# A change to a kernel

A Trainium2 kernel in raw Bass. Each change is traced through the code before it is run; then its result is given, and at the end why.

## The kernel

This version passes the check below. Lines that stand in the diff are not repeated here, as marked.

~~~python
from contextlib import ExitStack
import numpy as np
import concourse.bass as bass
from concourse import mybir
ALU = mybir.AluOpType
ACT = mybir.ActivationFunctionType
AX = mybir.AxisListType
F32 = mybir.dt.float32
F32R = mybir.dt.float32r
I32 = mybir.dt.int32
U32 = mybir.dt.uint32
P = 128
B = 512
# ... lines 14 to 27 stand in the diff
FR = F + 1
QUADS = 4
T0 = 7
DUOS = [[0, 1], [2, 3], [4, 5], [6]]
ND = len(DUOS)
G = 5
T1 = G * QUADS
SPREAD = [0, 3]
WIDE = [1, 2, 4]
SPREAD_FROM = [0, 4, 32, 12]
WIDE_FROM = [[8, 16], [28, 35], [20, 24]]
WHOLE = 2
VT = (G - 1) * QUADS
VG = G - 1
# ... lines 42 to 47 stand in the diff
    return n // G * VG + n % G + (n % G < WHOLE)
def slot1(g):
    return QUADS * (VG if g == WHOLE else g - (g > WHOLE))
def rows_of(f):
    return [2 * QUADS * (f - STEP * q) + 2 * q for q in range(QUADS) if 0 <= f - STEP * q < 2 * STEP]
def pairs():
    order = [(f, f) for f in range(F)] + [(i, j) for i in range(F) for j in range(i + 1, F)]
    return [order[P * t:P * t + P] for t in range(T0)]
def build(nc, ids, base, table, select, w0a, w0b, mix, w1, wt1, bt1, wt2, bt2, wt3, dense, out):
    with ExitStack() as ctx:
        def sb(name, shape, dt=F32):
            return ctx.enter_context(nc.sbuf_tensor(name, shape, dt))
        def ps(name, shape):
# ... lines 61 to 71 stand in the diff
        w0 = sb("w0", [P, T0, P])
        mix_sb = sb("mix_sb", [P, T0, F])
        w1_sb = sb("w1_sb", [P, T1, P])
        w1_hi = sb("w1_hi", [P, VT, P], F32R)
        w1_lo = sb("w1_lo", [P, VT, P], F32R)
        squares = sb("squares", [P, RING0, 2, N])
        z = sb("z", [P, RING, QUADS, N])
        z_hi = sb("z_hi", [P, RING, QUADS, N], F32R)
        z_lo = sb("z_lo", [P, RING, QUADS, N], F32R)
        staging = z[:, :, :, :].rearrange("p r a n -> p (r a n)")
        select_in = staging[:, 0:(T0 + len(SPREAD)) * P]
        w0b_sb = staging[:, (T0 + len(SPREAD)) * P:(2 * T0 + len(SPREAD)) * P]
        h = sb("h", [P, 2, N])
        direct = sb("direct", [HALF, N])
        cur1 = sb("cur1", [P, N])
        feat_a = sb("feat_a", [P, B])
        feat_b = sb("feat_b", [HALF + DENSE, B])
        wt1a_sb = sb("wt1a_sb", [P, M1])
        wt1b_sb = sb("wt1b_sb", [HALF + DENSE, M1])
        wt2_sb = sb("wt2_sb", [P, M1 // P, M2])
        wt3_sb = sb("wt3_sb", [P, M2 // P])
        bt1_sb = sb("bt1_sb", [P, M1 // P])
        bt2_sb = sb("bt2_sb", [P, M2 // P])
        y_sb = sb("y_sb", [1, B])
        spread = ps("spread", [P, QUADS, N])
# ... lines 97 to 108 stand in the diff
        mix_in = sem("mix_in")
        w1_in = sem("w1_in")
        mlp_in = sem("mlp_in")
        rows_ready = sem("rows_ready")
        select_ready = sem("select_ready")
        w0_ready = sem("w0_ready")
        mixed = sem("mixed")
        w1_hi_ready = sem("w1_hi_ready")
        w1_lo_ready = sem("w1_lo_ready")
        gathered = [sem(f"gathered_{b}") for b in range(BUFS)]
        found_hi_done = sem("found_hi_done")
        found_lo_done = sem("found_lo_done")
        rows_out = [sem(f"rows_out_{b}") for b in range(BUFS)]
        placed = [sem(f"placed_{b}") for b in range(BUFS)]
        filler_in = sem("filler_in")
        wide_in = [sem(f"wide_in_{i}") for i in range(len(WIDE))]
        summed = sem("summed")
        squared = sem("squared")
        contracted0 = sem("contracted0")
        h_ready = sem("h_ready")
        evicted0 = sem("evicted0")
        reduced0 = sem("reduced0")
        spread_done = sem("spread_done")
        multiplied = sem("multiplied")
        hi_done = sem("hi_done")
        lo_done = sem("lo_done")
        contracted1_hi = sem("contracted1_hi")
        contracted1 = sem("contracted1")
        evicted1 = sem("evicted1")
        reduced1 = sem("reduced1")
        hid1_done = sem("hid1_done")
        hid1_relu = sem("hid1_relu")
        hid2_done = sem("hid2_done")
        hid2_relu = sem("hid2_relu")
        y_done = sem("y_done")
        y_ready = sem("y_ready")
# ... lines 145 to 175 stand in the diff
                    sp.wait_ge(multiplied, G * (c - BUFS + 1))
                lay_out(c)
                if c >= BUFS:
                    sp.wait_ge(spread_done, len(SPREAD) * (c - BUFS + 1))
# ... lines 180 to 204 stand in the diff
        @block.gpsimd
        def _(pool):
            pool.wait_ge(rows_ready, 1)
# ... lines 208 to 254 stand in the diff
                    act.wait_ge(contracted1, G * CHUNKS - 2)
                act.wait_ge(hid1_done, m + 1 + (M1 // P if batch == late else 0))
                nc.scalar.activation(hid1[m][:, batch], hid1_acc[m][:, batch], ACT.Relu,
                                     bias=bt1_sb[:, m:m + 1]).then_inc(hid1_relu, 1)
            def hid2_act(m, batch):
                act.wait_ge(hid2_done, m + 1 + (M2 // P if batch == late else 0))
                nc.scalar.activation(hid2[m][:, batch], hid2_acc[m][:, batch], ACT.Relu,
# ... lines 262 to 304 stand in the diff
            hid2_act(0, early)
            evict1(CHUNKS - 1)
            hid2_act(1, early)
            for m in range(M1 // P):
                hid1_act(m, late)
            for m in range(M2 // P):
                hid2_act(m, late)
            act.wait_ge(y_done, 2)
            nc.scalar.activation(y_sb[:, :], y_acc, ACT.Copy).then_inc(y_ready, 1)
# ... lines 314 to 371 stand in the diff
                    if n + 1 < G * CHUNKS:
                        multiply(n + 1)
                    if is_v(n):
# ... lines 375 to 399 stand in the diff
                for _ in range(count):
                    nc.tensor.matmul(acc[:, :], select_sb[:, 0, :],
# ... lines 402 to 451 stand in the diff
                cols = slice(m * P, m * P + P)
                if m == 0 and batch == early:
                    pe.wait_ge(mlp_in, 16 * 8)
                    pe.wait_ge(reduced0, CHUNKS)
                    pe.wait_ge(reduced1, CHUNKS - 1)
                    pe.wait_ge(squared, ND * CHUNKS)
# ... lines 458 to 464 stand in the diff
                                 start=True, stop=False)
                nc.tensor.matmul(hid1_acc[m][:, batch], wt1a_sb[:, cols], feat_a[:, batch],
                                 start=False, stop=True).then_inc(hid1_done, 1)
            def hid2_of(m, batch):
                if batch == late:
                    pe.wait_ge(hid2_relu, m + 1)
                for k in range(M1 // P):
                    if m == 0:
                        pe.wait_ge(hid1_relu, k + 1 + (M1 // P if batch == late else 0))
                    last = nc.tensor.matmul(hid2_acc[m][:, batch], wt2_sb[:, k, m * P:m * P + P], hid1[k][:, batch],
                                            start=(k == 0), stop=(k == M1 // P - 1))
                last.then_inc(hid2_done, 1)
            def y_of(batch):
                for k in range(M2 // P):
                    pe.wait_ge(hid2_relu, k + 1 + (M2 // P if batch == late else 0))
# ... lines 480 to 493 stand in the diff
            for d in range(ND):
# ... lines 495 to 531 stand in the diff
            pe.wait_ge(reduced1, CHUNKS)
            for m in range(M1 // P):
                hid1_of(m, late)
            y_of(early)
            for m in range(M2 // P):
                hid2_of(m, late)
            y_of(late)
# ... lines 539 to 550 stand in the diff
    mix = np.zeros((T0 * P, F), np.float32)
    for t, tile_pairs in enumerate(pairs()):
        for r, (i, j) in enumerate(tile_pairs, HALF if t == T0 - 1 else 0):
            w0a[t * P + r] = from_w0[i, j]
            if i != j:
                w0b[t * P + r] = from_w0[j, i]
            for f in (i, j):
                row = rows_of(f)[0]
                select[row:row + 2, t, r] = 1.0
                mix[t * P + r, f] = -1.0 if i != j else 2.0
    w1 = np.zeros((P, T1, P), np.float32)
    from_w1 = np.asarray(inputs["L0_rec_W1"]).reshape(F, HALF, P)
    for i, g in enumerate(SPREAD):
        for q in range(QUADS):
            for a in range(2):
                f = SPREAD_FROM[q] + 2 * i + a
                row = [r for r in rows_of(f) if r // 32 == q][0]
                select[row:row + 2, T0 + i, HALF * a:HALF * a + HALF] = 1.0
                w1[HALF * a:HALF * a + HALF, slot1(g) + q] = from_w1[f]
    spread_fields = {SPREAD_FROM[q] + k for q in range(QUADS) for k in range(2 * len(SPREAD))}
    for i, g in enumerate(WIDE):
        for a in range(2):
            for k in range(QUADS):
                f = WIDE_FROM[i][a] + k
                if f not in spread_fields:
                    w1[HALF * a:HALF * a + HALF, slot1(g) + k] = from_w1[f]
# ... lines 577 to 584 stand in the diff
        "w0b": by_tile(w0b).reshape(P, T0 * P),
        "mix": by_tile(mix),
        "w1": w1,
        "wt1": np.asarray(inputs["W_top1"]),
        "bt1": np.ascontiguousarray(np.asarray(inputs["b_top1"]).reshape(M1 // P, P).T),
        "wt2": np.ascontiguousarray(np.asarray(inputs["W_top2"]).reshape(M1 // P, P, M2).transpose(1, 0, 2)),
        "bt2": np.ascontiguousarray(np.asarray(inputs["b_top2"]).reshape(M2 // P, P).T),
        "wt3": np.ascontiguousarray(np.asarray(inputs["W_top3"]).reshape(M2 // P, P).T),
        "dense": np.ascontiguousarray(np.asarray(inputs["dense_ctx"]).T),
    }
def kernel(**inputs):
    import concourse.bacc as bacc
    from concourse.bass_utils import run_bass_kernel_spmd
    nc = bacc.Bacc("TRN2", target_bir_lowering=False, num_devices=1)
    arrays, args = {}, []
    for name, a in layout(inputs).items():
        arrays[f"in_{name}_dram"] = a
        args.append(nc.dram_tensor(f"in_{name}_dram", a.shape, mybir.dt.from_np(a.dtype), kind="ExternalInput").ap())
    args.append(nc.dram_tensor("out_0_dram", (1, B), F32, kind="ExternalOutput").ap())
    build(nc, *args)
    got = run_bass_kernel_spmd(nc, [arrays], core_ids=[0]).results[0]["out_0_dram"]
    return got.reshape(B, 1)
~~~

## The check

Each version is built for the chip and then run in the instruction-level simulator with its race detector on. The run must end, and the outputs must be finite and agree with the reference within bounds. A version can fail by a data race, a semaphore race, a deadlock, NaN or inf, wrong values, a read of memory that it has not written, or a refusal by the build. The simulator fills memory that was never written with NaN and refuses most reads of bytes that still belong to an earlier tile.

## Change 1, to the kernel above

~~~diff
--- before.py
+++ after.py
@@ -14,14 +14,15 @@
 F = 39
 D = 16
 HALF = 64
-CB = 32
-N = CB * D
-CHUNKS = B // CB
-SETS = 3
-GP = SETS * F
-SLOTS = -(-CB // SETS)
-GW = SLOTS * D
-SET_COLS = [GW, GW, N - 2 * GW]
+SIZES = [16, 16] + [32] * 15
+CHUNKS = len(SIZES)
+START = [sum(SIZES[:c]) for c in range(CHUNKS)]
+WIDTH = [size * D for size in SIZES]
+N = max(WIDTH)
+GP = 125
+SLOTS = [-(-F * size // GP) for size in SIZES]
+SLOT0 = [sum(SLOTS[:c]) for c in range(CHUNKS)]
+GW = max(SLOTS) * D
 DENSE = 16
 M1, M2 = 512, 256
 STEP = 8
@@ -42,6 +43,7 @@
 RING = 3
 RING0 = 2
 BUFS = 3
+LATE = range(1, 7)
 def is_v(n):
     return n % G != WHOLE
 def v_count(n):
@@ -61,11 +63,11 @@
             return ctx.enter_context(nc.psum_tensor(name, shape, F32))
         def sem(name):
             return ctx.enter_context(nc.semaphore(name))
-        ids_sb = sb("ids_sb", [GP, CHUNKS * SLOTS], I32)
-        base_sb = sb("base_sb", [GP, 1])
-        rows_sb = sb("rows_sb", [GP, CHUNKS * SLOTS], U32)
+        ids_sb = sb("ids_sb", [GP, sum(SLOTS)], I32)
+        base_sb = sb("base_sb", [GP, sum(SLOTS)], I32)
+        rows_sb = sb("rows_sb", [GP, sum(SLOTS)], U32)
         found = sb("found", [GP, BUFS, 3, GW])
-        x_rows = nc.dram_tensor("x_rows", (BUFS, 3, FR, N), F32, kind="Internal")
+        x_rows = nc.dram_tensor("x_rows", (BUFS, 3, FR * N), F32, kind="Internal")
         x_wide = sb("x_wide", [P, len(WIDE), QUADS * N])
         x_parts = sb("x_parts", [P, BUFS, N], F32R)
         select_sb = sb("select_sb", [P, T0 + len(SPREAD), P], F32R)
@@ -97,12 +99,12 @@
         sums = ps("sums", [P, 2, N])
         acc0 = ps("acc0", [P, N])
         acc1 = ps("acc1", [P, N])
-        hid1 = [z[:, 2, m, :] for m in range(M1 // P)]
-        hid2 = [z[:, 0, m, :] for m in range(M2 // P)]
+        hid1 = [z[:, 1, m, :] for m in range(M1 // P)]
+        hid2 = [z[:, 2, m, :] for m in range(M2 // P)]
         hid1_acc = [sums[:, 0, :], sums[:, 1, :], acc0[:, :], spread[:, 0, :]]
         hid2_acc = [spread[:, 1 + m, :] for m in range(M2 // P)]
         y_acc = spread[0:1, 3, :]
-        early, late = slice(0, B - CB), slice(B - CB, B)
+        early, late = slice(0, START[-1]), slice(START[-1], B)
         ids_in = sem("ids_in")
         select_in_done = sem("select_in_done")
         w0_in = sem("w0_in")
@@ -145,31 +147,33 @@
         out_done = sem("out_done")
         def uses(c):
             return c // BUFS + 1
+        def gathers(c):
+            return sum(SLOTS[c % BUFS:c + 1:BUFS])
         block = ctx.enter_context(nc.Block())
         @block.sync
         def _(sp):
             def lay_out(c):
-                b = c % BUFS
+                b, w = c % BUFS, SLOTS[c] * D
                 sp.wait_ge(found_lo_done, c + 1)
-                for s, w in enumerate(SET_COLS):
-                    start = x_rows[b, 0, 0, GW * s:GW * s + 1]
-                    sp.dma_start(bass.AP(start.tensor, start.offset, [[N, F], [FR * N, 3], [1, w]]),
-                                 found[F * s:F * s + F, b, :, 0:w]).then_inc(rows_out[b], 16)
+                start = x_rows[b, 0, 0:1]
+                sp.dma_start(bass.AP(start.tensor, start.offset, [[w, GP], [FR * N, 3], [1, w]]),
+                             found[:, b, :, 0:w]).then_inc(rows_out[b], 16)
             def place(c):
-                b = c % BUFS
-                sp.wait_ge(rows_out[b], 16 * SETS * uses(c))
+                b, w = c % BUFS, WIDTH[c]
+                sp.wait_ge(rows_out[b], 16 * uses(c))
                 for half in range(2):
-                    start = x_rows[b, half, 0, 0:1]
-                    sp.dma_start(x_parts[half:P:2, b, :].bitcast(F32),
-                                 bass.AP(start.tensor, start.offset, [[N, 2 * STEP], [STEP * N, QUADS], [1, N]])
+                    start = x_rows[b, half, 0:1]
+                    sp.dma_start(x_parts[half:P:2, b, 0:w].bitcast(F32),
+                                 bass.AP(start.tensor, start.offset, [[w, 2 * STEP], [STEP * w, QUADS], [1, w]])
                                  ).then_inc(placed[b], 16)
             def widen(c, i):
+                w = WIDTH[c]
                 if c:
                     sp.wait_ge(multiplied, G * (c - 1) + WIDE[i] + 1)
                 for a, f in enumerate(WIDE_FROM[i]):
-                    sp.dma_start(x_wide[HALF * a:HALF * a + HALF, i, :],
-                                 x_rows[c % BUFS, 2, f:f + QUADS, :].rearrange("f n -> (f n)").unsqueeze(0)
-                                 .to_broadcast([HALF, QUADS * N])).then_inc(wide_in[i], 16)
+                    sp.dma_start(x_wide[HALF * a:HALF * a + HALF, i, 0:QUADS * w],
+                                 x_rows[c % BUFS, 2, f * w:(f + QUADS) * w].unsqueeze(0)
+                                 .to_broadcast([HALF, QUADS * w])).then_inc(wide_in[i], 16)
             def bring(c):
                 if c >= BUFS:
                     sp.wait_ge(placed[c % BUFS], 32 * uses(c - BUFS))
@@ -180,25 +184,28 @@
                     sp.wait_ge(summed, ND * (c - BUFS + 1))
                 place(c)
             sp.dma_start(ids_sb[:, :], ids).then_inc(ids_in, 16)
-            sp.dma_start(w1_sb[:, :, :], w1).then_inc(w1_in, 16)
-            for dst, src in ((wt1a_sb[:, :], wt1[HALF:HALF + P, :]),
-                             (wt1b_sb[0:HALF, :], wt1[0:HALF, :]),
-                             (wt1b_sb[HALF:, :], wt1[HALF + P:, :]),
-                             (wt2_sb[:, :, :], wt2), (wt3_sb[:, :], wt3), (bt1_sb[:, :], bt1),
-                             (bt2_sb[:, :], bt2), (feat_b[HALF:, :], dense)):
-                sp.dma_start(dst, src).then_inc(mlp_in, 16)
-            sp.wait_ge(filler_in, 16)
+            sp.dma_start(w0[:, :, :], w0a).then_inc(w0_in, 16)
+            sp.dma_start(mix_sb[:, :, :], mix).then_inc(mix_in, 16)
+            sp.wait_ge(filler_in, 32)
             bring(0)
-            widen(0, 0)
-            widen(0, 1)
+            for i in range(len(WIDE)):
+                widen(0, i)
             bring(1)
-            widen(0, 2)
-            bring(2)
             for c in range(CHUNKS - 1):
-                for i in range(len(WIDE)):
-                    widen(c + 1, i)
-                if c + BUFS < CHUNKS:
-                    bring(c + BUFS)
+                widen(c + 1, 0)
+                widen(c + 1, 1)
+                if c + 2 < CHUNKS and c + 2 not in LATE:
+                    bring(c + 2)
+                widen(c + 1, 2)
+                if c + 2 < CHUNKS and c + 2 in LATE:
+                    bring(c + 2)
+                if c == 2:
+                    for dst, src in ((wt1a_sb[:, :], wt1[HALF:HALF + P, :]),
+                                     (wt1b_sb[0:HALF, :], wt1[0:HALF, :]),
+                                     (wt1b_sb[HALF:, :], wt1[HALF + P:, :]),
+                                     (wt2_sb[:, :, :], wt2), (wt3_sb[:, :], wt3), (bt1_sb[:, :], bt1),
+                                     (bt2_sb[:, :], bt2), (feat_b[HALF:, :], dense)):
+                        sp.dma_start(dst, src).then_inc(mlp_in, 16)
             sp.wait_ge(y_ready, 1)
             sp.dma_start(out, y_sb[:, :]).then_inc(out_done, 16)
             sp.wait_ge(out_done, 16)
@@ -208,47 +215,52 @@
             for c in range(CHUNKS):
                 b = c % BUFS
                 if c >= BUFS:
-                    pool.wait_ge(rows_out[b], 16 * SETS * uses(c - BUFS))
-                for s in range(SLOTS):
+                    pool.wait_ge(rows_out[b], 16 * uses(c - BUFS))
+                for s in range(SLOTS[c]):
+                    i = SLOT0[c] + s
                     pool.indirect_dma_start(
                         out=found[:, b, 2, s * D:s * D + D], out_offset=None, in_=table,
-                        in_offset=bass.IndirectOffsetOnAxis(ap=rows_sb[:, c * SLOTS + s:c * SLOTS + s + 1], axis=0)
+                        in_offset=bass.IndirectOffsetOnAxis(ap=rows_sb[:, i:i + 1], axis=0)
                     ).then_inc(gathered[b], 16)
         @block.scalar
         def _(act):
             def split(c):
-                b = c % BUFS
-                act.wait_ge(gathered[b], 16 * SLOTS * uses(c))
-                nc.scalar.activation(found[:, b, 0, :].bitcast(F32R), found[:, b, 2, :],
+                b, w = c % BUFS, SLOTS[c] * D
+                act.wait_ge(gathered[b], 16 * gathers(c))
+                nc.scalar.activation(found[:, b, 0, 0:w].bitcast(F32R), found[:, b, 2, 0:w],
                                      ACT.Copy).then_inc(found_hi_done, 1)
             def square(q):
-                n = len(DUOS[q % ND])
+                w, n = WIDTH[q // ND], len(DUOS[q % ND])
                 rows = slice(0, P) if n == 2 else slice(HALF, P)
                 act.wait_ge(summed, q + 1)
                 if q >= RING0:
                     act.wait_ge(contracted0, q - RING0 + 1)
-                nc.scalar.activation(squares[rows, q % RING0, 0:n, :], sums[rows, 0:n, :], ACT.Square).then_inc(squared, 1)
+                nc.scalar.activation(squares[rows, q % RING0, 0:n, 0:w], sums[rows, 0:n, 0:w],
+                                     ACT.Square).then_inc(squared, 1)
             def evict0(c):
-                par = c % 2
+                par, w = c % 2, WIDTH[c]
                 act.wait_ge(contracted0, ND * (c + 1))
                 if c >= 2:
                     act.wait_ge(multiplied, G * (c - 1))
-                nc.scalar.activation(h[0:HALF, par, :], acc0[0:HALF, :], ACT.Relu, scale=0.5).then_inc(h_ready, 1)
-                nc.scalar.activation(h[HALF:P, par, :], acc0[0:HALF, :], ACT.Relu, scale=0.5).then_inc(h_ready, 1)
+                nc.scalar.activation(h[0:HALF, par, 0:w], acc0[0:HALF, 0:w], ACT.Relu, scale=0.5).then_inc(h_ready, 1)
+                nc.scalar.activation(h[HALF:P, par, 0:w], acc0[0:HALF, 0:w], ACT.Relu, scale=0.5).then_inc(h_ready, 1)
                 if c:
                     act.wait_ge(reduced0, c)
-                nc.scalar.activation(direct[:, :], acc0[HALF:P, :], ACT.Relu, scale=0.5).then_inc(evicted0, 1)
+                nc.scalar.activation(direct[:, 0:w], acc0[HALF:P, 0:w], ACT.Relu, scale=0.5).then_inc(evicted0, 1)
             def evict1(c):
+                w = WIDTH[c]
                 act.wait_ge(contracted1, G * (c + 1))
                 if c:
                     act.wait_ge(reduced1, c)
-                nc.scalar.activation(cur1[:, :], acc1[:, :], ACT.Relu).then_inc(evicted1, 1)
+                nc.scalar.activation(cur1[:, 0:w], acc1[:, 0:w], ACT.Relu).then_inc(evicted1, 1)
             def high_part(n):
                 act.wait_ge(multiplied, n + 1)
                 if n >= RING and is_v(n - RING):
                     act.wait_ge(lo_done, v_count(n - RING))
                     act.wait_ge(contracted1_hi, v_count(n - RING))
-                nc.scalar.activation(z_hi[:, n % RING], z[:, n % RING], ACT.Copy).then_inc(hi_done, 1)
+                w = WIDTH[n // G]
+                nc.scalar.activation(z_hi[:, n % RING, :, 0:w], z[:, n % RING, :, 0:w],
+                                     ACT.Copy).then_inc(hi_done, 1)
             def hid1_act(m, batch):
                 if m == 0 and batch == early:
                     act.wait_ge(mlp_in, 16 * 8)
@@ -262,43 +274,54 @@
                                      bias=bt2_sb[:, m:m + 1]).then_inc(hid2_relu, 1)
             act.dma_start(base_sb[:, :], base).then_inc(ids_in, 16)
             act.dma_start(select_in, select).then_inc(select_in_done, 16)
-            filler = x_rows[0, 0, F, 0:1]
-            act.dma_start(bass.AP(filler.tensor, filler.offset, [[3 * FR * N, BUFS], [FR * N, 2], [1, N]]),
-                          select[0:2 * BUFS, 0:N].rearrange("(b h) n -> b h n", h=2)).then_inc(filler_in, 16)
-            act.dma_start(w0[:, :, :], w0a).then_inc(w0_in, 16)
+            filler = x_rows[0, 0, 0:1]
+            for w, count in ((N, BUFS), (WIDTH[0], 2)):
+                act.dma_start(bass.AP(filler.tensor, filler.offset + F * w, [[3 * FR * N, count], [FR * N, 2], [1, w]]),
+                              select[0:2 * count, 0:w].rearrange("(b h) n -> b h n", h=2)).then_inc(filler_in, 16)
             act.dma_start(w0b_sb, w0b).then_inc(w0_in, 16)
-            act.dma_start(mix_sb[:, :, :], mix).then_inc(mix_in, 16)
+            act.dma_start(w1_sb[:, :, :], w1).then_inc(w1_in, 16)
             act.wait_ge(select_in_done, 16)
             nc.scalar.activation(select_sb[:, :, :].rearrange("p t m -> p (t m)"), select_in,
                                  ACT.Copy).then_inc(select_ready, 1)
+            split(0)
             act.wait_ge(w1_in, 16)
             nc.scalar.activation(w1_hi[:, :, :], w1_sb[:, 0:VT, :], ACT.Copy).then_inc(w1_hi_ready, 1)
-            split(0)
             for d in range(ND):
                 square(d)
+            split(1)
             evict0(0)
-            split(1)
             high_part(0)
-            high_part(1)
-            square(ND)
-            square(ND + 1)
             for c in range(CHUNKS):
+                nxt = ND * (c + 1)
                 for g in range(G):
                     n = G * c + g
                     if g == 0 and c:
                         evict1(c - 1)
-                    if g < 2 and c + 1 < CHUNKS:
-                        square(ND * (c + 1) + 2 + g)
-                    if g > 2 and c + 2 < CHUNKS:
-                        square(ND * (c + 2) + g - 3)
-                    if 0 < n < G * CHUNKS - 1 and is_v(n + 1):
+                    if c == 1:
+                        if g == 0:
+                            split(2)
+                        if g == 3:
+                            square(nxt)
+                        if g == 4:
+                            square(nxt + 1)
+                    elif c + 1 in LATE:
+                        if g < ND:
+                            square(nxt + g)
+                    elif c + 1 < CHUNKS and 1 + g < ND:
+                        square(nxt + 1 + g)
+                    if g == G - 1 and c + 2 < CHUNKS and c + 2 not in LATE:
+                        square(nxt + ND)
+                    if n == 2 * G - 1:
+                        square(nxt + 2)
+                        square(nxt + 3)
+                        evict0(2)
+                        split(3)
+                    if n + 1 < G * CHUNKS and is_v(n + 1):
                         high_part(n + 1)
-                    if g == 2 and c + 1 < CHUNKS:
+                    if c != 1 and g == (3 if c + 1 in LATE else 2) and c + 1 < CHUNKS:
                         evict0(c + 1)
-                    if n == 1:
-                        split(2)
-                    if g == G - 1 and c + BUFS < CHUNKS:
-                        split(c + BUFS)
+                    if c > 1 and c + 2 < CHUNKS and g == (G - 1 if c + 2 in LATE else 2):
+                        split(c + 2)
                     if c == CHUNKS - 1 and g > 2:
                         for m in [[0, 1], [2, 3]][g - 3]:
                             hid1_act(m, early)
@@ -314,58 +337,59 @@
         @block.vector
         def _(dve):
             def split(c):
-                b = c % BUFS
+                b, w = c % BUFS, SLOTS[c] * D
                 dve.wait_ge(found_hi_done, c + 1)
-                nc.vector.tensor_tensor(found[:, b, 1, :].bitcast(F32R), found[:, b, 2, :], found[:, b, 0, :],
+                nc.vector.tensor_tensor(found[:, b, 1, 0:w].bitcast(F32R), found[:, b, 2, 0:w], found[:, b, 0, 0:w],
                                         ALU.subtract).then_inc(found_lo_done, 1)
             def multiply(n):
                 c, g = n // G, n % G
+                w = WIDTH[c]
                 if g == 0:
                     dve.wait_ge(h_ready, 2 * (c + 1))
                 if g in SPREAD:
                     dve.wait_ge(spread_done, len(SPREAD) * c + SPREAD.index(g) + 1)
-                    x = spread[:, :, :]
+                    x = spread[:, :, 0:w]
                 else:
                     dve.wait_ge(wide_in[WIDE.index(g)], 32 * (c + 1))
-                    x = x_wide[:, WIDE.index(g), :].rearrange("p (t n) -> p t n", n=N)
+                    x = x_wide[:, WIDE.index(g), 0:QUADS * w].rearrange("p (t n) -> p t n", n=w)
                 if n >= RING and is_v(n - RING):
                     dve.wait_ge(lo_done, v_count(n - RING))
                 elif n >= RING:
                     dve.wait_ge(contracted1, n - RING + 1)
-                nc.vector.tensor_tensor(z[:, n % RING], x,
-                                        h[:, c % 2, :].unsqueeze(1).to_broadcast([P, QUADS, N]),
+                nc.vector.tensor_tensor(z[:, n % RING, :, 0:w], x,
+                                        h[:, c % 2, 0:w].unsqueeze(1).to_broadcast([P, QUADS, w]),
                                         ALU.mult).then_inc(multiplied, 1)
             def low_part(n):
                 dve.wait_ge(hi_done, v_count(n))
                 if n >= RING and is_v(n - RING):
                     dve.wait_ge(contracted1, n - RING + 1)
-                nc.vector.tensor_tensor(z_lo[:, n % RING], z[:, n % RING], z_hi[:, n % RING],
+                w = WIDTH[n // G]
+                nc.vector.tensor_tensor(z_lo[:, n % RING, :, 0:w], z[:, n % RING, :, 0:w], z_hi[:, n % RING, :, 0:w],
                                         ALU.subtract).then_inc(lo_done, 1)
             def reduce0(c):
                 dve.wait_ge(evicted0, c + 1)
-                nc.vector.tensor_reduce(feat_b[0:HALF, c * CB:c * CB + CB],
-                                        direct[:, :].rearrange("p (b d) -> p b d", d=D), AX.X,
+                nc.vector.tensor_reduce(feat_b[0:HALF, START[c]:START[c] + SIZES[c]],
+                                        direct[:, 0:WIDTH[c]].rearrange("p (b d) -> p b d", d=D), AX.X,
                                         ALU.add).then_inc(reduced0, 1)
             def reduce1(c):
                 dve.wait_ge(evicted1, c + 1)
-                nc.vector.tensor_reduce(feat_a[:, c * CB:c * CB + CB],
-                                        cur1[:, :].rearrange("p (b d) -> p b d", d=D), AX.X,
+                nc.vector.tensor_reduce(feat_a[:, START[c]:START[c] + SIZES[c]],
+                                        cur1[:, 0:WIDTH[c]].rearrange("p (b d) -> p b d", d=D), AX.X,
                                         ALU.add).then_inc(reduced1, 1)
             dve.wait_ge(ids_in, 32)
-            nc.vector.tensor_scalar(rows_sb[:, :], ids_sb[:, :], base_sb[:, 0:1], None,
-                                    ALU.add).then_inc(rows_ready, 1)
+            nc.vector.tensor_tensor(rows_sb[:, :], ids_sb[:, :], base_sb[:, :], ALU.add).then_inc(rows_ready, 1)
+            split(0)
             dve.wait_ge(w0_in, 32)
             nc.vector.tensor_tensor(w0[:, :, :], w0[:, :, :], w0b_sb.rearrange("p (t m) -> p t m", m=P),
                                     ALU.add).then_inc(w0_ready, 1)
             dve.wait_ge(mixed, 1)
             nc.vector.tensor_copy(w0[0:F, 0, :], acc1[0:F, 0:P]).then_inc(w0_ready, 1)
-            split(0)
             dve.wait_ge(w1_hi_ready, 1)
             nc.vector.tensor_tensor(w1_lo[:, :, :], w1_sb[:, 0:VT, :], w1_hi[:, :, :],
                                     ALU.subtract).then_inc(w1_lo_ready, 1)
+            split(1)
             dve.wait_ge(select_ready, 1)
             multiply(0)
-            split(1)
             for c in range(CHUNKS):
                 for g in range(G):
                     n = G * c + g
@@ -375,25 +399,28 @@
                         low_part(n)
                     if n == 0:
                         reduce0(0)
-                    if n == 1:
+                    if n == G:
                         split(2)
+                    if n == 2 * G - 1:
+                        split(3)
                     if g == 1 and c:
                         reduce1(c - 1)
                     if g == G - 1 and c + 1 < CHUNKS:
                         reduce0(c + 1)
-                    if g == G - 1 and c + BUFS < CHUNKS:
-                        split(c + BUFS)
+                    if c > 1 and c + 2 < CHUNKS and g == (G - 1 if c + 2 in LATE else 2):
+                        split(c + 2)
             reduce1(CHUNKS - 1)
         @block.tensor
         def _(pe):
             def add_up(q):
                 c = q // ND
+                w = WIDTH[c]
                 if q % ND == 0:
                     pe.wait_ge(placed[c % BUFS], 32 * uses(c))
                 if q:
                     pe.wait_ge(squared, q)
                 for a, t in enumerate(DUOS[q % ND]):
-                    last = nc.tensor.matmul(sums[:, a, :], select_sb[:, t, :], x_parts[:, c % BUFS, :],
+                    last = nc.tensor.matmul(sums[:, a, 0:w], select_sb[:, t, :], x_parts[:, c % BUFS, 0:w],
                                             start=True, stop=True)
                 last.then_inc(summed, 1)
             def keep_busy(acc, count):
@@ -402,50 +429,53 @@
                                      select_sb[:, 0:N // P, :].rearrange("p t m -> p (t m)"), start=True, stop=True)
             def contract0(q):
                 c, d = q // ND, q % ND
+                w = WIDTH[c]
                 if d == 0 and c:
                     pe.wait_ge(evicted0, c)
                 pe.wait_ge(squared, q + 1)
                 rows = slice(0, P) if d < ND - 1 else slice(HALF, P)
                 for a, t in enumerate(DUOS[d]):
-                    last = nc.tensor.matmul(acc0[:, :], w0[rows, t, :], squares[rows, q % RING0, a, :],
+                    last = nc.tensor.matmul(acc0[:, 0:w], w0[rows, t, :], squares[rows, q % RING0, a, 0:w],
                                             start=(t == 0), stop=(t == T0 - 1))
                 last.then_inc(contracted0, 1)
             def spread_out(n):
                 c, i = n // G, SPREAD.index(n % G)
+                w = WIDTH[c]
                 if i:
                     pe.wait_ge(multiplied, G * c + SPREAD[i - 1] + 1)
                 elif c:
                     pe.wait_ge(multiplied, G * (c - 1) + SPREAD[-1] + 1)
                 for q in range(QUADS):
                     rows = slice(32 * q, 32 * q + 32)
-                    last = nc.tensor.matmul(spread[:, q, :], select_sb[rows, T0 + i, :], x_parts[rows, c % BUFS, :],
+                    last = nc.tensor.matmul(spread[:, q, 0:w], select_sb[rows, T0 + i, :], x_parts[rows, c % BUFS, 0:w],
                                             start=True, stop=True)
                 last.then_inc(spread_done, 1)
             def contract1_hi(n):
                 c, g, r = n // G, n % G, n % RING
+                w = WIDTH[c]
                 if g == 0 and c:
                     pe.wait_ge(evicted1, c)
                 pe.wait_ge(hi_done, v_count(n))
                 for a in range(QUADS):
                     t = slot1(g) + a
-                    nc.tensor.matmul(acc1[:, :], w1_hi[:, t, :], z_hi[:, r, a, :], start=(t == 0), stop=False)
-                    last = nc.tensor.matmul(acc1[:, :], w1_lo[:, t, :], z_hi[:, r, a, :], start=False, stop=False)
+                    nc.tensor.matmul(acc1[:, 0:w], w1_hi[:, t, :], z_hi[:, r, a, 0:w], start=(t == 0), stop=False)
+                    last = nc.tensor.matmul(acc1[:, 0:w], w1_lo[:, t, :], z_hi[:, r, a, 0:w], start=False, stop=False)
                 last.then_inc(contracted1_hi, 1)
             def contract1_lo(n):
-                g, r = n % G, n % RING
+                g, r, w = n % G, n % RING, WIDTH[n // G]
                 pe.wait_ge(lo_done, v_count(n))
                 for a in range(QUADS):
-                    last = nc.tensor.matmul(acc1[:, :], w1_hi[:, slot1(g) + a, :], z_lo[:, r, a, :],
+                    last = nc.tensor.matmul(acc1[:, 0:w], w1_hi[:, slot1(g) + a, :], z_lo[:, r, a, 0:w],
                                             start=False, stop=(g == G - 1 and a == QUADS - 1))
                 last.then_inc(contracted1, 1)
             def contract1_whole(n, beside):
-                r = n % RING
+                r, w = n % RING, WIDTH[n // G]
                 pe.wait_ge(multiplied, n + 1)
-                nc.tensor.matmul(acc1[:, :], w1_sb[0:HALF, VT, :], z[0:HALF, r, 0, :], start=False, stop=False)
+                nc.tensor.matmul(acc1[:, 0:w], w1_sb[0:HALF, VT, :], z[0:HALF, r, 0, 0:w], start=False, stop=False)
                 if beside is not None:
                     contract0(beside)
                 for a in range(1, QUADS):
-                    last = nc.tensor.matmul(acc1[:, :], w1_sb[:, VT + a, :], z[:, r, a, :],
+                    last = nc.tensor.matmul(acc1[:, 0:w], w1_sb[:, VT + a, :], z[:, r, a, 0:w],
                                             start=False, stop=False)
                 last.then_inc(contracted1, 1)
             def hid1_of(m, batch):
@@ -458,7 +488,7 @@
                 if m == 2 and batch == early:
                     pe.wait_ge(evicted0, CHUNKS)
                 if m == 3 and batch == early:
-                    pe.wait_ge(multiplied, G * CHUNKS)
+                    pe.wait_ge(multiplied, G * (CHUNKS - 1) + SPREAD[-1] + 1)
                 if batch == late:
                     pe.wait_ge(hid1_relu, m + 1)
                 nc.tensor.matmul(hid1_acc[m][:, batch], wt1b_sb[:, cols], feat_b[:, batch],
@@ -480,14 +510,15 @@
                     last = nc.tensor.matmul(y_acc[:, batch], wt3_sb[:, k:k + 1], hid2[k][:, batch],
                                             start=(k == 0), stop=(k == M2 // P - 1))
                 last.then_inc(y_done, 1)
+            pe.wait_ge(select_ready, 1)
+            keep_busy(acc0, 14)
             pe.wait_ge(w0_ready, 1)
             pe.wait_ge(mix_in, 16)
             for t in range(T0):
                 last = nc.tensor.matmul(acc1[0:F, 0:P], mix_sb[:, t, :], w0[:, t, :],
                                         start=(t == 0), stop=(t == T0 - 1))
             last.then_inc(mixed, 1)
-            pe.wait_ge(select_ready, 1)
-            keep_busy(acc0, 30)
+            keep_busy(acc0, 5)
             add_up(0)
             spread_out(0)
             pe.wait_ge(w0_ready, 2)
@@ -495,37 +526,55 @@
                 if d + 1 < ND:
                     add_up(d + 1)
                 contract0(d)
-            keep_busy(acc1, 14)
+            keep_busy(acc1, 12)
             pe.wait_ge(w1_in, 16)
             pe.wait_ge(w1_lo_ready, 1)
             for c in range(CHUNKS):
+                nxt = ND * (c + 1)
                 for g in range(G):
                     n = G * c + g
-                    if n == 0:
-                        contract1_hi(0)
-                        add_up(ND)
-                        add_up(ND + 1)
-                        contract0(ND)
-                    elif g == 0:
+                    if g == 0 and c:
                         contract1_lo(n - 1)
-                    if (n + 2) % G in SPREAD and n + 2 < G * CHUNKS:
+                    if (n + 2) % G in SPREAD and n + 2 < G * CHUNKS and n + 2 != 2 * G:
                         spread_out(n + 2)
-                    if g < 2 and c + 1 < CHUNKS:
-                        add_up(ND * (c + 1) + 2 + g)
-                        contract0(ND * (c + 1) + 1 + g)
-                    if g > 2 and c + 2 < CHUNKS:
-                        add_up(ND * (c + 2) + g - 3)
-                    if g == G - 1 and c + 2 < CHUNKS:
-                        contract0(ND * (c + 2))
-                    if c == CHUNKS - 1 and g >= 2:
-                        for m in [[0], [1], [2, 3]][g - 2]:
+                    if c == 1:
+                        if g == 4:
+                            add_up(nxt + 1)
+                            contract0(nxt)
+                    elif c + 1 in LATE:
+                        if 0 < g < ND:
+                            add_up(nxt + g)
+                            contract0(nxt + g - 1)
+                    elif c + 1 < CHUNKS and 1 + g < ND:
+                        add_up(nxt + 1 + g)
+                        contract0(nxt + g)
+                    if c == CHUNKS - 1 and g > 2:
+                        for m in [[0, 1], [2, 3]][g - 3]:
                             hid1_of(m, early)
                     if g and is_v(n - 1):
                         contract1_lo(n - 1)
-                    if n and is_v(n):
+                    if is_v(n):
                         contract1_hi(n)
-                    elif n:
-                        contract1_whole(n, ND * (c + 1) + ND - 1 if c + 1 < CHUNKS else None)
+                    elif c + 1 < CHUNKS and c + 1 not in LATE:
+                        contract1_whole(n, nxt + ND - 1)
+                    else:
+                        contract1_whole(n, None)
+                    if c == 1:
+                        if g == 3:
+                            add_up(nxt)
+                            spread_out(n + 2)
+                        if g == 4:
+                            for d in range(1, ND):
+                                if d + 1 < ND:
+                                    add_up(nxt + d + 1)
+                                contract0(nxt + d)
+                    elif c + 1 in LATE:
+                        if g == 0:
+                            add_up(nxt)
+                        if g == ND - 1:
+                            contract0(nxt + ND - 1)
+                    if g == G - 1 and c + 2 < CHUNKS and c + 2 not in LATE:
+                        add_up(nxt + ND)
             hid2_of(0, early)
             contract1_lo(G * CHUNKS - 1)
             hid2_of(1, early)
@@ -539,12 +588,15 @@
 def layout(inputs):
     ids = np.ascontiguousarray(inputs["ids"]).astype(np.int32)
     tables = [np.ascontiguousarray(inputs[f"tbl_{f}"]) for f in range(F)]
-    by_set = np.zeros((SETS, F, CHUNKS, SLOTS), np.int32)
-    for s, cols in enumerate(SET_COLS):
-        w = cols // D
-        rows = ids.reshape(CHUNKS, CB, F)[:, s * SLOTS:s * SLOTS + w]
-        by_set[s, :, :, 0:w] = rows.transpose(2, 0, 1)
-    starts = np.cumsum([0] + [t.shape[0] for t in tables])[:F].astype(np.float32)
+    starts = np.cumsum([0] + [t.shape[0] for t in tables])[:F].astype(np.int32)
+    by_slot, base = np.zeros((2, GP, sum(SLOTS)), np.int32)
+    for c, size in enumerate(SIZES):
+        cols = slice(SLOT0[c], SLOT0[c] + SLOTS[c])
+        flat, flat_base = np.zeros((2, GP * SLOTS[c]), np.int32)
+        flat[0:F * size] = ids[START[c]:START[c] + size].T.reshape(-1)
+        flat_base[0:F * size] = np.repeat(starts, size)
+        by_slot[:, cols] = flat.reshape(GP, SLOTS[c])
+        base[:, cols] = flat_base.reshape(GP, SLOTS[c])
     from_w0 = np.asarray(inputs["L0_rec_W0"]).reshape(F, F, P)
     w0a, w0b = np.zeros((2, T0 * P, P), np.float32)
     select = np.zeros((P, T0 + len(SPREAD), P), np.float32)
@@ -577,8 +629,8 @@
     def by_tile(a):
         return np.ascontiguousarray(a.reshape(T0, P, -1).transpose(1, 0, 2))
     return {
-        "ids": by_set.reshape(GP, CHUNKS * SLOTS),
-        "base": np.tile(starts, SETS).reshape(GP, 1),
+        "ids": by_slot,
+        "base": base,
         "table": np.concatenate(tables),
         "select": select.reshape(P, (T0 + len(SPREAD)) * P),
         "w0a": by_tile(w0a),
~~~

### Trace

1. The diff, in order.
- Constants: `SIZES` gives 17 chunks (16, 16, then 15 of 32). `GP` goes 117 to 125, `SLOTS` is 5, 5, 10..., `GW` is 160, and `LATE` is 1..6.
- Buffers: `ids_sb`, `base_sb` and `rows_sb` are [125,160]. `x_rows` is flat per part. `hid1` moves to z slot 1 and `hid2` to slot 2.
- sync: one `lay_out` DMA per chunk, `place`/`widen` by width, a new order of `bring`, and later MLP loads.
- gpsimd: per-chunk slot counts.
- scalar: widths, two filler DMAs, a new order of `split`, `square`, `evict0`, `high_part`.
- vector: widths, integer add of `base_sb`, a new order of `split`.
- tensor: widths, `keep_busy` counts, a new order of `add_up`, `contract0`, `spread_out`, and a new wait for `hid1_of(3)`.
- `layout`: flat ids and bases.

2. Does the flat layout match? `flat` is field-major, f·size+b, reshaped to [125, SLOTS]. `lay_out` writes partition p at p·w with w = SLOTS·16, so entry k lands at 16k. Field f begins at f·size·16 = f·WIDTH, as `place` reads it. START[-1] = 480 and the sizes sum to 512. The layouts agree.

3. Does the padding harm the filler row? At size 32, 125·160 = 20000 elements cover 39·512 = 19968 plus 32. At size 16, 10000 covers 9984 plus 16. The excess comes from id 0, base 0, a finite table row. Each part holds 20480, so nothing crosses into the next. Row 39 starts at 19968 or 9984. The filler loop writes 512 wide in three buffers and 256 wide in buffers 0 and 1, where chunks 0 and 1 live. Part 2 needs none: `widen` stops at 35+4 = 39 rows. `sp.wait_ge(filler_in, 32)` precedes `bring(0)`, so the overlapping writes are ordered and every byte `place` reads is written.

4. Gathers. Pool increments `gathered[b]` 16 per slot. Chunk 3 waits 16·(5+10) = 240, chunk 2 waits 160, chunk 4 waits 240. The gather of c+3 waits `rows_out[b]` at 16·uses(c), now one DMA per chunk, so the full count means what it must. Only `0:w` is read from `found`, all of it gathered.

5. The ids add. `tensor_tensor` reads two int32 tensors on VectorE and writes U32. The Trainium skill says the engine computes in fp32 and is exact only below 2^24. The old line used an fp32 base through the same ALU. The table length is not printed, but the new form adds no rounding beyond the old one. `ids_in` at 32 covers both loads.

6. SBUF: `found` loses 9·16·4 = 576 bytes per partition, ids and rows lose 128 together, base gains 636. The net is about -68, so space closes.

7. Startup. ACT: select copy, `split(0)`, w1 high part, squares 0..3, `split(1)`, `evict0(0)`, `high_part(0)`. DVE: rows, `split(0)`, w0 work, w1 low, `split(1)`, `multiply(0)`. PE waits `select_ready`, then w0, which DVE signals after `split(0)`. That split needs only `rows_ready`, the gathers and ACT. DVE `split(1)` waits for ACT `split(1)`, which precedes `evict0(0)`, so there is no cycle. `keep_busy(acc1, 12)` follows `w0_ready` 2, after DVE's read of acc1. `multiply(0)` overwrites the staging in z after `select_ready` and after PE's mix, which itself needed the w0b addition complete.

8. Chunk 0 loop. PE at g=0: `contract1_hi(0)`, then `add_up(4)`, placed by `bring(1)`. ACT: `square(4)`, `high_part(1)`. At g=1..3 PE does `add_up(5..7)` with `contract0(4..6)`, then `contract0(7)` after `contract1_hi(3)`. ACT squares 5..7, and at g=3 runs `high_part(4)` then `evict0(1)`. `high_part(4)` needs `multiply(4)`, issued by DVE at n=3. `multiply(5)` at n=4 then has h_ready 4 and `spread_out(5)` from PE n=3.

9. Chunk 1, the special case. Could `split(2)` come too late?
- sync: `widen(1,2)` waits multiplied 5, then `bring(2)` waits found_lo_done 3.
- ACT at n=5: `evict1(0)` (PE's `contract1_lo(4)` comes first), `split(2)`. DVE at n=5: `multiply(6)`, `low_part(5)`, `split(2)`; `high_part(5)` was at ACT n=4.
- PE at n=8: `contract1_hi(8)`, `add_up(8)`, `spread_out(10)`, which waits multiplied 9 (DVE n=7). ACT n=8: `square(8)`, `high_part(9)`.
- PE at n=9: `add_up(9)`, `contract0(8)`, lo(8), hi(9), then 10 and 11. ACT: squares 9, 10, 11, `evict0(2)`, `split(3)`, `high_part(10)`. DVE: `multiply(10)` waits h_ready 6, then `low_part(9)` and `split(3)`. lo(8) needs `low_part(8)`, DVE n=8, before `multiply(10)`. `evict0(2)` needs reduced0 2, given at n=4. No cycle.

10. Late chunks. For chunk 3, PE at n=10 needs placed[0]. `bring(3)` follows `widen(2,2)` (multiplied 10) and `split(3)`, which DVE issues at n=9 ahead of anything needing chunk 3. Chunk 6: `split(6)` at c=4, g=4, after `multiply(25)` and `high_part(25)`. Closed.

11. Transition and middle. Chunk 7: `split(7)` at c=5, g=2; `bring(7)` waits multiplied 25 and spread_done 10; PE `add_up(28)` at n=29 and ACT `square(28)` match. Chunk 6 still finishes through the late branch with `evict0(6)` at g=3. For c=6, squares 29..31 at g=0..2, contract0 28..30 there and 31 inside `contract1_whole(32, 31)`, then `evict0(7)`. Splits cover 0, 1, 2, 3, then 4..16 once each on both engines. Each chunk gets four `add_up`, `square` and `contract0` in order.

12. Buffer reuse. `bring(c)` waits placed, multiplied 5(c-2), spread_done and summed of chunk c-3 before overwriting DRAM and x_parts. The multiplied count also implies `wide_in` arrived, so chunk c-3's reads of part 2 ended. `widen(c,i)` is always after `bring(c)`: iteration c-1 widens what iteration c-2 brought. `add_up` precedes every first `spread_out` of its chunk, so `placed` covers both; `n + 2 != 2 * G` removes the one that step 9 moved.

13. Widths. For 256 columns, z, z_hi, z_lo, h, squares, acc0 and acc1 are all written and read at `0:w`. `x_wide` is packed as 4·w and rearranged with n=w. A `start` clears the bank's bits, and no other group is open in that bank.

14. Tail. The last n is 84 in slot 0, 83 in slot 2, 82 in slot 1. `hid1` uses slot 1: the printed `contracted1` wait of 83 means whole(82) has read it. `hid2` uses slot 2: PE's `contract1_lo(83)` waited lo_done before `hid2_of` signals hid2_done. hid1_of(3) writes spread bank 0 after multiplied 84, that is `multiply(83)`, the last reader of spread; 84 reads `x_wide`. Reduced1 16 comes from DVE at n=81, before PE needs it at n=83. `mlp_in` still waits for all 128.

15. Weighing: no fault followed. The riskiest access is `hid1_of(3)` into spread bank 0 while `multiply(84)` may run, closed by `pe.wait_ge(multiplied, G * (CHUNKS - 1) + SPREAD[-1] + 1)`. The riskiest order is n=9, closed in step 9. The residue is an unseen builder rule or a missed cycle. The forecast is a pass.

Verdict before the run: it passes the check (chance of passing: 88 in 100).

### Result

The version passed the check.

## Why change 1 passed

A near version failed with a data race:

~~~text
RaceCondition: Single-core race (core 0)
READ(x_parts) without proper synchronization with prior op WRITE(x_parts) that updates placed_2 to 16, but this READ only waited on placed_2 >= 0. The prior op is SDMA packets on HWDGE queue of SP (qSPDynamicHW) engines 0,1,2,3,4,5,6,7,8,9,10,11,12,13,14,15 (#22 on engine 0).
Prior Instruction I-84 :  SP DMACopy wait:S[rows_out_2]>=16 out=[dt.float32@x_parts_set+1024:[[3072, 64], [1, 1], [1, 512]]] in=[dt.float32@x_rows_set+122880:[[512, 16], [4096, 4], [1, 512]]] queue=qSPDynamicHW mode=Copy oob_is_err=True cce_op=AluOpType.bypass single_packet=False ant_dge_precooked=False  update:S[placed_2]+=16
[cut]
~~~

From that version to this one:

~~~diff
--- before.py
+++ after.py
@@ -195,8 +195,8 @@
                 widen(c + 1, 0)
                 widen(c + 1, 1)
-                if c + 2 < CHUNKS and c + 1 not in LATE:
+                if c + 2 < CHUNKS and c + 2 not in LATE:
                     bring(c + 2)
                 widen(c + 1, 2)
-                if c + 2 < CHUNKS and c + 1 in LATE:
+                if c + 2 < CHUNKS and c + 2 in LATE:
                     bring(c + 2)
                 if c == 2:
@@ -321,5 +321,5 @@
                     if c != 1 and g == (3 if c + 1 in LATE else 2) and c + 1 < CHUNKS:
                         evict0(c + 1)
-                    if c > 1 and c + 2 < CHUNKS and g == (G - 1 if c + 1 in LATE else 2):
+                    if c > 1 and c + 2 < CHUNKS and g == (G - 1 if c + 2 in LATE else 2):
                         split(c + 2)
                     if c == CHUNKS - 1 and g > 2:
@@ -408,5 +408,5 @@
                     if g == G - 1 and c + 1 < CHUNKS:
                         reduce0(c + 1)
-                    if c > 1 and c + 2 < CHUNKS and g == (G - 1 if c + 1 in LATE else 2):
+                    if c > 1 and c + 2 < CHUNKS and g == (G - 1 if c + 2 in LATE else 2):
                         split(c + 2)
             reduce1(CHUNKS - 1)
@@ -536,5 +536,5 @@
                     if g == 0 and c:
                         contract1_lo(n - 1)
-                    if (n + 2) % G in SPREAD and n + 2 < G * CHUNKS:
+                    if (n + 2) % G in SPREAD and n + 2 < G * CHUNKS and n + 2 != 2 * G:
                         spread_out(n + 2)
                     if c == 1:
@@ -563,4 +563,5 @@
                         if g == 3:
                             add_up(nxt)
+                            spread_out(n + 2)
                         if g == 4:
                             for d in range(1, ND):
~~~

The easiest thing to break is the first TensorE read of chunk 2 from `x_parts`. `spread_out` waits only on `multiplied`, and on TensorE `placed` is waited on only in `add_up` at `q % ND == 0`. The code's rule is therefore that `add_up(8)` must be issued before `spread_out(10)`. At n = 8 the general line would issue `spread_out(10)` first. Here `n + 2 != 2 * G` blocks that call, and `spread_out(n + 2)` stands after `add_up(nxt)`, whose wait is `placed[2]` >= 32.

The near version had no such exclusion, so its `spread_out(10)` came before `add_up(8)` with only `multiplied` >= 9 behind it. The other lines that differ, in `bring` and `split`, take effect only at c = 5 and move chunk 7 alone. Its message fits. I-84 writes `x_parts` at offset 1024, which is buffer 2, with 512 columns. It updates `placed_2` to 16, while the read waited on `placed_2 >= 0`. That is the first half of `place(2)`. The message does not name the reading instruction; it is likely the first `spread_out(10)` matmul.

Every other chunk has its first `add_up` ahead of its first `spread_out`; for chunk 0, `add_up(0)` stands directly before `spread_out(0)`. Chunk 1 has `add_up(4)` at n = 0 against `spread_out(5)` at n = 3, and chunk 7 has `add_up(28)` at n = 29 against `spread_out(35)` at n = 33.

On a chip. No chip run of this version is shown, and a pass in the simulator leaves that open.

The trace in hindsight. The forecast was right. Steps 9 and 12 decided it: step 9 lists `add_up(8)` before `spread_out(10)` at n = 8, and step 12 says `placed` covers both and that `n + 2 != 2 * G` removes the early call. Step 15 names `hid1_of(3)` and the n = 9 order as the riskiest places, while the near run broke at n = 8, which step 12 had closed. The pass settles, for the simulator, the doubt in step 15 about a builder rule or a missed cycle. The table length that step 5 left open is not printed, and the simulator's agreement covers only the tested ids.

To carry over. When a special schedule delays the one call that waits for a buffer's DMA, check that every other reader of that buffer on the same engine is still issued after that call.
